# A change to a kernel

A Trainium2 kernel in raw Bass. Each change is traced through the code before it is run; then its result is given, and at the end why.

## The inputs

From the reference program:

~~~python
kernel_name = 'mk_conv_preact_d2_conv_nhwc256_r2_291665'
_drawn_inputs = setup_inputs
def setup_inputs(seed: int=0):
    np.random.seed(seed)
    _w = jnp.asarray
    def _rec_inputs():
        import jax
        import jax.numpy as jnp
        _gk = jax.random.key(seed)
        x = 7.22e-05 + 1 * jax.random.normal(jax.random.fold_in(_gk, 1), (32, 32, 32, 128), jnp.float32)
        return x
    x = _rec_inputs()
    def _L0_conv_setup():
        import jax, jax.numpy as jnp
        import numpy as np
        B, V, H, CIN, S = (32, 32, 32, 128, 128)
        key = jax.random.key(seed)
        k1, k2 = jax.random.split(key)
        x = jax.random.normal(k1, (B, V, H, CIN), dtype=jnp.float32)
        accumulators = jax.random.uniform(k2, (V, H, CIN, S), dtype=jnp.float32, minval=0.1, maxval=1.1)
        return {'x': x, 'accumulators': accumulators}
    _L0_conv_all = _L0_conv_setup()
    _L0_conv_in = {k: v for k, v in _L0_conv_all.items() if k in ('accumulators',)}
    del _L0_conv_all
    def _L1_conv_setup():
        import jax, jax.numpy as jnp
        import numpy as np
        NEG_SLOPE = 0.01
        LN_EPS = 1e-05
        L2_EPS = 1e-12
        key = jax.random.key(seed)
        ks = jax.random.split(key, 8)
        B, T, N, C = (16, 32, 32, 128)
        local_feat = jax.random.normal(ks[0], (B, T, N, C), dtype=jnp.float32)
        global_feat = jax.random.normal(ks[1], (B, C), dtype=jnp.float32)
        pos = jax.random.normal(ks[2], (B, T * N, 3), dtype=jnp.float32)
        adj_w = jax.random.normal(ks[3], (C, C), dtype=jnp.float32) * (1.0 / np.sqrt(C))
        affine_w = jax.random.normal(ks[4], (C, C), dtype=jnp.float32) * np.sqrt(2.0 / C)
        affine_b = jnp.zeros((C,), dtype=jnp.float32)
        ln_g = jnp.ones((C,), dtype=jnp.float32)
        ln_b = jnp.zeros((C,), dtype=jnp.float32)
        return {'local_feat': local_feat, 'global_feat': global_feat, 'pos': pos, 'adj_w': adj_w, 'affine_w': affine_w, 'affine_b': affine_b, 'ln_g': ln_g, 'ln_b': ln_b}
    _L1_conv_all = _L1_conv_setup()
    _L1_conv_in = {k: v for k, v in _L1_conv_all.items() if k in ('global_feat', 'pos', 'adj_w', 'affine_w', 'affine_b', 'ln_g', 'ln_b')}
    del _L1_conv_all
    return {'x': x, 'L0_conv_accumulators': _L0_conv_in['accumulators'], 'L1_conv_global_feat': _L1_conv_in['global_feat'], 'L1_conv_pos': _L1_conv_in['pos'], 'L1_conv_adj_w': _L1_conv_in['adj_w'], 'L1_conv_affine_w': _L1_conv_in['affine_w'], 'L1_conv_affine_b': _L1_conv_in['affine_b'], 'L1_conv_ln_g': _L1_conv_in['ln_g'], 'L1_conv_ln_b': _L1_conv_in['ln_b']}
def setup_inputs(seed=0):
    import zlib
    import numpy as np
    out = dict(_drawn_inputs(seed))
    spreads = {'L1_conv_affine_b': (0.0, 0.1), 'L1_conv_ln_g': (1.0, 0.2), 'L1_conv_ln_b': (0.0, 0.1)}
    factors = {}
    for name, (base, spread) in spreads.items():
        noise = np.random.default_rng([zlib.crc32(name.encode()), seed]).standard_normal(out[name].shape)
        drawn = base * np.exp(spread * noise) if base else spread * noise
        out[name] = jnp.asarray(drawn.astype(out[name].dtype))
    for name, factor in factors.items():
        out[name] = (out[name] * factor).astype(out[name].dtype)
    return out
~~~

## The kernel

This version passes the check below. Parts that the changes do not touch are left out, as marked.

~~~python
from contextlib import ExitStack
import concourse.bass as bass
import numpy as np
from concourse import mybir
F32 = mybir.dt.float32
F32R = mybir.dt.float32r
I32 = mybir.dt.int32
ALU = mybir.AluOpType
ACT = mybir.ActivationFunctionType
AX = mybir.AxisListType
P = 128
B = 32
NPOS = 1024
C = 128
G = 32
GC = C // G
GN_EPS, LN_EPS, NORM_MIN, SLOPE, SHARP = 1e-5, 1e-5, 1e-12, 0.01, 5.0
# ... lines 18 to 20 left out
CP = Q * CJ
NCH = NPOS // CP
GP = 128
GCH = GP // CP
NGR = NPOS // GP
WS = 4
LOADS = 16
# ... lines 28 to 33 stand in the diff
UN = 2 * TT
RING = 4
LAG = 4
PAIRS = 3
AWAY = 5
BACK = 9
CAST = (3, 7, 11, 14)
QR = NPOS // Q
QH = HW // Q
def casts_before(g):
    return (g // UN) * len(CAST) + sum(k < g % UN for k in CAST)
def build(nc, x, acc, adj_w, aff_w, aff_b, ln_g, ln_b, out, norm_rows, factor_rows):
    ctx = ExitStack()
    with ctx:
        def sem(name):
            return ctx.enter_context(nc.semaphore(name))
        def sb(name, shape, dt=F32, c=ctx):
            return c.enter_context(nc.sbuf_tensor(name, shape, dt))
        X = sb("X", [P, B, NPOS])
# ... lines 53 to 57 left out
        ones = sb("ones", [P, 32])
        Whi = sb("Whi", [P, C], F32R)
        Wlo = sb("Wlo", [P, C], F32R)
        lbc = sb("lbc", [P, 1])
        lb01 = sb("lb01", [P, 1])
        RS = sb("RS", [P, B])
        NB = sb("NB", [P, B])
        flag = sb("flag", [1, 1], I32)
        l0 = ExitStack()
        Wt = sb("Wt", [P, WS, CP, C], c=l0)
# ... lines 68 to 73 stand in the diff
        aff_sb = sb("aff_sb", [P, C], c=tmp)
        bB = sb("bB", [P, P], c=tmp)
        gB = sb("gB", [P, C], c=tmp)
        squares = sb("squares", [P, C], c=tmp)
        bcol = sb("bcol", [P, 1], c=tmp)
# ... lines 79 to 91 stand in the diff
        l1 = ExitStack()
        ZB = sb("ZB", [P, NPOS], c=l1)
        SQ = sb("SQ", [P, NPOS], c=l1)
        nTh = sb("nTh", [P, 2, NPOS], F32R, l1)
        nTl = sb("nTl", [P, 2, NPOS], F32R, l1)
        uTh = sb("uTh", [P, 3, HW], F32R, l1)
        uTl = sb("uTl", [P, 3, HW], F32R, l1)
        hh = sb("hh", [P, 4, HT, C], F32R, l1)
        hl = sb("hl", [P, 4, HT, C], F32R, l1)
        Ph = sb("Ph", [P, RING, HW], F32R, l1)
        Pl = sb("Pl", [P, RING, HW], F32R, l1)
        OpF = sb("OpF", [P, 2, HW], c=l1)
        n2x = sb("n2x", [P, QR], c=l1)
        n2y = sb("n2y", [P, QR], c=l1)
        n2a = sb("n2a", [P, QR], c=l1)
        qy = sb("qy", [P, QH], c=l1)
        qa = sb("qa", [P, QH], c=l1)
        gmx = sb("gmx", [P, 1], c=l1)
        gnm = sb("gnm", [P, 1], c=l1)
        l1.close()
        room = [X[:, B - AWAY + i, :] for i in range(AWAY)]
        ZT = [ZB[:, :], room[0]]
        pairs = [OpF[:, :, :]] + [r.rearrange("p (t c) -> p t c", t=2) for r in room[1:PAIRS]]
        hf = room[3].rearrange("p (e c) -> p e c", e=2)
        qys = [qy[:, :], room[4][:, 0:QH]]
        Op, F = OpF[:, 0, :], OpF[:, 1, :]
        GT = OpF[:, :, :].rearrange("p t c -> p (t c)")
# ... lines 119 to 124 stand in the diff
        W0, W1 = PS[:, 6, :], PS[:, 7, :]
        params_loaded = sem("params_loaded")
# ... lines 127 to 130 left out
        bound_summed = sem("bound_summed")
        flag_ready = sem("flag_ready")
# ... lines 133 to 138 stand in the diff
        exps_ready = sem("exps_ready")
        products_ready = sem("products_ready")
# ... lines 141 to 143 left out
        x_added = sem("x_added")
        spilled = [sem(f"spilled{i}") for i in range(AWAY)]
# ... lines 146 to 148 left out
        z_ready = sem("z_ready")
# ... lines 150 to 154 left out
        rn_loaded = sem("rn_loaded")
        nT_ready = sem("nT_ready")
        nTh_ready = sem("nTh_ready")
        nTl_ready = sem("nTl_ready")
# ... lines 159 to 163 left out
        hh_ready = sem("hh_ready")
        hl_ready = sem("hl_ready")
# ... lines 166 to 201 left out
        GD_TILE, GA_TILE, GP_TILE = 3, 1, 3
        GD_PREP, GA_PREP, GP_PREP = 18, 3, 5
        GD_FIN, GA_FIN, GP_FIN = 9, 2, 2
# ... lines 205 to 209 left out
        def _(sp):
# ... lines 211 to 213 left out
            for t, v in ((bcol, aff_b), (lbc, ln_b)):
                sp.dma_start(t[:, :], v.rearrange("(c o) -> c o", o=1)).then_inc(params_loaded, 16)
            for i in range(LOADS):
                sp.dma_start(X[:, i * IPL:(i + 1) * IPL, :],
                             x[:, i * IPL:(i + 1) * IPL, :]).then_inc(image_loaded[i], 16)
            for ch in range(NCH):
                if ch >= WS:
                    sp.wait_ge(products_ready, ch - WS + 1)
                sp.dma_start(Wt[:, ch % WS, :, :], acc[ch, :, :].rearrange("k (i s) -> k i s", s=C))\
                    .then_inc(weights_loaded[ch % WS], 16)
            def spill(i):
                sp.dma_start(out[B - AWAY + i, :, :], room[i]).then_inc(spilled[i], 16)
            def load_rn(b):
                sp.wait_ge(n2_steps, 3 * (b + 1))
                sp.dma_start(norm_rows[b, :].rearrange("(q n) -> q n", q=Q), n2y[0:P:32, :]).then_inc(n2_kept, 16)
                sp.wait_ge(n2_kept, 16 * (b + 1))
                if b:
                    sp.wait_ge(nTl_ready, b)
                sp.dma_start(SQ[:, :], norm_rows[b:b + 1, :].broadcast_to([P, NPOS])).then_inc(rn_loaded, 16)
            def load_rq(b, e):
                n = 2 * b + e
                sp.wait_ge(q_steps, 3 * (n + 1))
                sp.dma_start(factor_rows[n, :].rearrange("(q n) -> q n", q=Q), qys[e][0:P:32, :]).then_inc(q_kept, 16)
                sp.wait_ge(q_kept, 16 * (n + 1))
                sp.dma_start(fac_of(n), factor_rows[n:n + 1, :].broadcast_to([P, HW])).then_inc(rq_loaded[e], 16)
            def store(b, e):
                sp.wait_ge(residual_added, 2 * b + e + 1)
                sp.dma_start(out[b, :, half(e)], X[:, place(b), half(e)]).then_inc(stored, 16)
# ... lines 242 to 248 stand in the diff
                    if b >= 2:
                        store(b - 2, 0)
                        store(b - 2, 1)
                    if b == BACK:
                        sp.wait_ge(stored, 16 * 2 * (BACK - 1))
                        for i in range(AWAY):
                            sp.wait_ge(spilled[i], 16)
# ... lines 256 to 261 left out
                sp.wait_ge(stored, 16 * 2 * B)
            def general():
                with sp.Fori(0, B) as b:
                    sp.wait_ge(g_dve, b * GD + 5)
                    for q in range(Q):
                        sp.dma_start(SQ[:, q * QR:(q + 1) * QR], broadcast(n2y[32 * q:32 * q + 1, :])).then_inc(g_dma, 16)
                    for e in (0, 1):
                        at = GD_PREP + TT * GD_TILE + e * GD_FIN
                        sp.wait_ge(g_dve, b * GD + (at + 5))
# ... lines 271 to 273 left out
                        sp.wait_ge(g_dve, b * GD + (at + 9))
# ... lines 275 to 284 left out
        def _(pool):
# ... lines 286 to 315 left out
            def unit_tokens(b):
                pool.wait_ge(z_ready, b + 1)
                pool.wait_ge(rn_loaded, 16 * (b + 1))
                pool.tensor_tensor(SQ[:, :], ZT[b % 2], SQ[:, :], ALU.mult).then_inc(nT_ready, 1)
            def tokens_lower(b):
                pool.wait_ge(nTh_ready, b + 1)
                pool.tensor_tensor(nTl[:, b % 2, :], SQ[:, :], nTh[:, b % 2, :].bitcast(F32),
                                   ALU.subtract).then_inc(nTl_ready, 1)
            def values_lower(b, e):
                pool.wait_ge(hh_ready, 2 * b + e + 1)
                s = hslot(b, e)
                pool.tensor_tensor(hl[:, s, :, :].rearrange("p t c -> p (t c)"), hf[:, e, :],
                                   hh[:, s, :, :].rearrange("p t c -> p (t c)").bitcast(F32), ALU.subtract)\
                    .then_inc(hl_ready, 1)
# ... lines 330 to 333 left out
            def add_residual(b, e):
                n = 2 * b + e
                pool.wait_ge(leaky_done, n + 1)
# ... lines 337 to 343 stand in the diff
                        unit_tokens(b + 1)
                    if b >= 2:
                        add_residual(b - 2, 1)
                    if b + 1 < B:
                        values_lower(b + 1, 0)
                        tokens_lower(b + 1)
                        values_lower(b + 1, 1)
# ... lines 351 to 353 left out
            pool.wait_ge(flag_ready, 1)
            bounded = pool.value_load(flag[0:1, 0:1], min_val=0, max_val=1)
# ... lines 356 to 372 stand in the diff
                                   bias=NB[:, b:b + 1], scale=RS[:, b:b + 1]).then_inc(exps_ready, 1)
            def logs(c):
                act.wait_ge(products_ready, c + 1)
                if c >= 2:
# ... lines 377 to 385 stand in the diff
                if g + 1 < NGR:
                    if i == 0 and g:
# ... lines 388 to 400 stand in the diff
                    act.wait_ge(returned, 16 * AWAY)
                act.activation(ZT[b % 2], X[:, place(b), :], ACT.Square, bias=NB[:, b:b + 1], scale=RS[:, b:b + 1])\
                    .then_inc(sq_ready, 1)
            def norm_roots(b):
                act.wait_ge(n2_clamped, b + 1)
                act.activation(n2a[:, :], n2x[:, :], ACT.Ln).then_inc(n2_roots, 1)
                act.wait_ge(n2_roots, 2 * b + 1)
                if b:
                    act.wait_ge(n2_kept, 16 * b)
                act.activation(n2y[:, :], n2a[:, :], ACT.Exp, scale=-0.5).then_inc(n2_roots, 1)
            def tokens_upper(b):
                act.wait_ge(nT_ready, b + 1)
                act.activation(nTh[:, b % 2, :], SQ[:, :], ACT.Copy).then_inc(nTh_ready, 1)
            def queries_upper(b, e):
                act.wait_ge(queries_made, 2 * b + e + 1)
                if b and e == 0:
                    act.wait_ge(logits_ready, UN * (b - 1) + TT)
                act.activation(uTh[:, uslot(b, e), :], W0, ACT.Copy).then_inc(uTh_ready, 1)
            def values_upper(b, e):
                act.wait_ge(hf_ready, 2 * b + e + 1)
                if b >= 2:
                    act.wait_ge(attended, UN * (b - 2) + TT + HT * (e + 1))
                act.activation(hh[:, hslot(b, e), :, :].rearrange("p t c -> p (t c)"), hf[:, e, :], ACT.Copy)\
                    .then_inc(hh_ready, 1)
            def weights(b, k):
# ... lines 426 to 428 left out
                if k not in CAST:
                    if g >= RING:
                        act.wait_ge(attended, g - RING + 1)
                    act.activation(Ph[:, g % RING, :], sl, ACT.Exp, scale=SHARP)
                act.activation(sl, sl, ACT.Exp, scale=SHARP).then_inc(weights_ready, 1)
            def take_output(b, e):
                n = 2 * b + e
                act.wait_ge(attended, UN * b + (e + 1) * TT)
                if n >= PAIRS:
                    act.wait_ge(residual_added, n - PAIRS + 1)
                elif n:
                    act.wait_ge(spilled[n], 16)
                act.activation(out_of(n), OO[e], ACT.Copy).then_inc(output_taken, 1)
                act.activation(fac_of(n), OO[e], ACT.Square).then_inc(output_taken, 1)
            def deviation_roots(b, e):
                n = 2 * b + e
                act.wait_ge(q_made, n + 1)
                if n:
                    act.wait_ge(q_steps, 3 * n)
                act.activation(qa[:, :], (W0, W1)[e][:, 0:QH], ACT.Ln).then_inc(q_roots, 1)
# ... lines 449 to 451 left out
                elif e:
                    act.wait_ge(spilled[4], 16)
                act.activation(qys[e], qa[:, :], ACT.Exp, scale=-0.5).then_inc(q_roots, 1)
            def shift_rows(b, e):
# ... lines 456 to 478 stand in the diff
                        if k == 7 and b + 2 < B:
# ... lines 480 to 495 stand in the diff
                    act.activation(SQ[:, :], ZB[:, :], ACT.Square).then_inc(g_act, 1)
                    act.wait_ge(g_dve, d + 2)
                    act.activation(n2a[:, :], n2x[:, :], ACT.Ln).then_inc(g_act, 1)
                    act.wait_ge(g_act, a + 2)
                    act.activation(n2y[:, :], n2a[:, :], ACT.Exp, scale=-0.5).then_inc(g_act, 1)
                    for t in range(TT):
                        act.wait_ge(g_dve, d + (GD_PREP + t * GD_TILE + 2))
                        act.activation(ZB[:, :], PS[:, 0:2, :].rearrange("p a c -> p (a c)"), ACT.Exp,
                                       bias=gnm[:, :], scale=SHARP).then_inc(g_act, 1)
                    for e in (0, 1):
                        at = GP_PREP + TT * GP_TILE + e * GP_FIN
                        act.wait_ge(g_pe, p + (at + 1))
                        act.activation(qa[:, :], W1[:, 0:QH], ACT.Ln).then_inc(g_act, 1)
                        act.wait_ge(g_act, a + (GA_PREP + TT * GA_TILE + e * GA_FIN + 1))
                        act.activation(qy[:, :], qa[:, :], ACT.Exp, scale=-0.5).then_inc(g_act, 1)
            act.wait_ge(flag_ready, 1)
# ... lines 512 to 517 left out
        def _(dve):
# ... lines 519 to 521 left out
            dve.tensor_scalar(bB[:, :], ident[:, :], 0.0, bcol[:, :], ALU.mult, ALU.add).then_inc(setup_steps, 1)
# ... lines 523 to 526 left out
            dve.tensor_tensor(Wlo[:, :], adj_sb[:, :], Whi[:, :].bitcast(F32), ALU.subtract).then_inc(setup_steps, 1)
# ... lines 528 to 535 left out
            dve.tensor_scalar(flag[0:1, 0:1], SETUP[0:1, 3 * C:3 * C + 1], SHARP**4, LIMIT**4, ALU.mult, ALU.is_le)\
                .then_inc(flag_ready, 1)
# ... lines 538 to 586 stand in the diff
                dve.wait_ge(transposed, c + 1)
                xc = X[:, :, c * CP:(c + 1) * CP].rearrange("p b (q j) -> p b q j", j=CJ)
                dve.tensor_tensor(xc, TR[c % 2].rearrange("p (j q b) -> p b q j", j=CJ, q=Q), xc, ALU.add)\
                    .then_inc(x_added, 1)
                m, i = divmod(c, per)
                if m:
                    if i == 0:
                        dve.wait_ge(x_added, per * m)
# ... lines 595 to 604 stand in the diff
                    .then_inc(z_ready, 1)
            def clamp(b):
                dve.wait_ge(n2_made, b + 1)
                dve.tensor_scalar(n2x[:, :], W0[:, 0:QR], NORM_MIN**2, None, ALU.max).then_inc(n2_clamped, 1)
            def inverse_norms(b):
                dve.wait_ge(n2_roots, 2 * b + 2)
                dve.scalar_tensor_tensor(out=n2a[:, :], in0=n2x[:, :], scalar=-0.5, in1=n2y[:, :], op0=ALU.mult,
                                         op1=ALU.mult).then_inc(n2_steps, 1)
                dve.wait_ge(n2_steps, 3 * b + 1)
                dve.tensor_tensor(n2a[:, :], n2a[:, :], n2y[:, :], ALU.mult).then_inc(n2_steps, 1)
                dve.wait_ge(n2_steps, 3 * b + 2)
                dve.scalar_tensor_tensor(out=n2y[:, :], in0=n2a[:, :], scalar=1.5, in1=n2y[:, :], op0=ALU.add,
                                         op1=ALU.mult).then_inc(n2_steps, 1)
            def queries_lower(b, e):
                dve.wait_ge(uTh_ready, 2 * b + e + 1)
                dve.tensor_tensor(uTl[:, uslot(b, e), :], W0, uTh[:, uslot(b, e), :].bitcast(F32), ALU.subtract)\
                    .then_inc(uTl_ready, 1)
            def values_full(b, e):
                dve.wait_ge(values_made, 2 * b + e + 1)
                if b:
                    dve.wait_ge(hl_ready, 2 * (b - 1) + e + 1)
                elif e == 0:
                    dve.wait_ge(spilled[3], 16)
                dve.tensor_tensor(hf[:, e, :].rearrange("p (t c) -> p t c", c=C), W1.rearrange("p (t c) -> p t c", c=C),
                                  b1[:, :].unsqueeze(1).broadcast_to([P, HT, C]), ALU.add).then_inc(hf_ready, 1)
# ... lines 630 to 640 left out
            def inverse_deviations(b, e):
# ... lines 642 to 649 left out
                dve.scalar_tensor_tensor(out=y, in0=qa[:, :], scalar=1.5, in1=y, op0=ALU.add,
                                         op1=ALU.mult).then_inc(q_steps, 1)
            def leaky(b, e):
                n = 2 * b + e
# ... lines 654 to 669 stand in the diff
                        if k == 6 and b + 2 < B:
                            clamp(b + 2)
                            tokens(b + 2)
                        if k == 7 and 1 <= b <= B:
# ... lines 674 to 682 stand in the diff
            def general():
                with dve.Fori(0, B) as b:
                    d, p, a = b * GD, b * GPE, b * GA
                    xb = X[:, bass.ds(b, 1), :].rearrange("c o n -> c (o n)")
                    def step(i):
                        dve.wait_ge(g_dve, d + i)
                    dve.tensor_scalar(ZB[:, :], xb, RS[:, bass.ds(b, 1)], NB[:, bass.ds(b, 1)], ALU.mult, ALU.add)\
# ... lines 690 to 701 left out
                    dve.tensor_tensor(GT, ZB[:, :], SQ[:, :], ALU.mult).then_inc(g_dve, 1)
                    step(6)
                    dve.tensor_copy(nTh[:, 0, :], GT).then_inc(g_dve, 1)
# ... lines 705 to 722 left out
                    for t in range(TT):
                        at, pt = GD_PREP + t * GD_TILE, GP_PREP + t * GP_TILE
# ... lines 725 to 730 left out
                    for e in (0, 1):
                        at, pt = GD_PREP + TT * GD_TILE + e * GD_FIN, GP_PREP + TT * GP_TILE + e * GP_FIN
# ... lines 733 to 750 left out
                        dve.tensor_scalar(F[:, :], F[:, :], lbc[:, :], None, ALU.add).then_inc(g_dve, 1)
                        step(at + 7)
                        dve.scalar_tensor_tensor(out=F[:, :], in0=F[:, :], scalar=SLOPE, in1=F[:, :], op0=ALU.mult,
                                                 op1=ALU.max).then_inc(g_dve, 1)
                        step(at + 8)
                        xv = X[:, bass.ds(b, 1), half(e)].rearrange("c o n -> c (o n)")
                        dve.tensor_tensor(xv, xv, F[:, :], ALU.add).then_inc(g_dve, 1)
            dve.wait_ge(flag_ready, 1)
            bounded = dve.value_load(flag[0:1, 0:1], min_val=0, max_val=1)
# ... lines 760 to 766 stand in the diff
            pe.wait_ge(consts_made, NCONST)
            pe.wait_ge(params_loaded, 16 * 5)
# ... lines 769 to 771 left out
            pe.wait_ge(setup_steps, 10)
            pe.matmul(SETUP[:, 2 * C:3 * C], adj_sb[:, :], adj_sb[:, :], start=True, stop=True)\
# ... lines 774 to 785 stand in the diff
                if c >= 2:
                    pe.wait_ge(logs_ready, c - 1)
                for q in range(Q):
                    pe.matmul(PS[32 * q:32 * q + 32, 2 * u + 1, :], ones[:, :],
# ... lines 790 to 801 left out
            def transposes(c):
                u = c % 2
                pe.wait_ge(diff_ready, c + 1)
                if c >= 2:
                    pe.wait_ge(x_added, c - 1)
# ... lines 807 to 809 left out
            for c in range(NCH + 2):
                if c < NCH:
                    sums(c)
                if c >= 2:
# ... lines 814 to 820 stand in the diff
                return pe.matmul(out_, ll, rh, start=False, stop=stop)
# ... lines 822 to 836 left out
            def norms(b):
                pe.wait_ge(sq_ready, b + 1)
                if b >= 3:
                    pe.wait_ge(q_steps, 3 * (2 * (b - 3)) + 1)
                elif b == 2:
                    pe.wait_ge(uTl_ready, 2)
                elif b == 1:
                    pe.wait_ge(n2_clamped, 1)
                norms_into(W0, ZT[b % 2]).then_inc(n2_made, 1)
            def queries(b, e):
                if e:
                    pe.wait_ge(uTl_ready, 2 * b + 1)
                else:
                    pe.wait_ge(nTl_ready, b + 1)
                    if b + 1 < B:
                        pe.wait_ge(n2_clamped, b + 2)
                    else:
                        pe.wait_ge(q_steps, 3 * (2 * (b - 2)) + 1)
                h = half(e)
                three(W0, Whi[:, :], Wlo[:, :], nTh[:, b % 2, h], nTl[:, b % 2, h]).then_inc(queries_made, 1)
            def values(b, e):
                if e:
                    pe.wait_ge(hf_ready, 2 * b + 1)
                else:
                    pe.wait_ge(z_ready, b + 1)
                    if b >= 3:
                        pe.wait_ge(leaky_done, 2 * (b - 3) + 1)
                    elif b:
                        pe.wait_ge(hf_ready, 2 * b)
                values_into(W1, ZT[b % 2], e).then_inc(values_made, 1)
# ... lines 867 to 901 left out
            def rows(b, e):
# ... lines 903 to 905 left out
                    pe.wait_ge(q_steps, 3 * (n + 1) + 1)
# ... lines 907 to 925 stand in the diff
                        if k == 6 and b + 2 < B:
# ... lines 927 to 935 stand in the diff
            def general():
                with pe.Fori(0, B) as b:
                    d, a = b * GD, b * GA
                    pe.wait_ge(g_act, a + 1)
                    norms_into(W1, SQ[:, :]).then_inc(g_pe, 1)
                    pe.wait_ge(g_dve, d + 8)
                    for e, w in ((0, W0), (1, W1)):
                        three(w, Whi[:, :], Wlo[:, :], nTh[:, 0, half(e)], nTl[:, 0, half(e)]).then_inc(g_pe, 1)
# ... lines 944 to 947 left out
                    for t in range(TT):
                        e, q = divmod(t, HT)
                        at = GD_PREP + t * GD_TILE
# ... lines 951 to 957 left out
                        if t:
                            pe.wait_ge(g_dve, d + at)
# ... lines 960 to 963 left out
                        pe.wait_ge(g_dve, d + (at + 3))
# ... lines 965 to 971 left out
                    for e in (0, 1):
                        at = GD_PREP + TT * GD_TILE + e * GD_FIN
                        pe.wait_ge(g_dve, d + (at + 2))
                        deviations_into(W1, F).then_inc(g_pe, 1)
                        pe.wait_ge(g_dve, d + (at + 5))
                        pe.matmul(W0, Bm[:, :], Op[:, :], start=True, stop=True).then_inc(g_pe, 1)
                    pe.wait_ge(g_dve, d + GD)
            pe.wait_ge(flag_ready, 1)
            bounded = pe.value_load(flag[0:1, 0:1], min_val=0, max_val=1)
# ... lines 981 to 986 stand in the diff
    import concourse.bacc as bacc
    from concourse.bass_utils import run_bass_kernel_spmd
    arrays = {
        "x": np.asarray(x).reshape(B, NPOS, C).transpose(2, 0, 1),
        "acc": np.asarray(L0_conv_accumulators).reshape(NCH, CP, C, C).transpose(0, 2, 1, 3).reshape(NCH, C, CP * C),
# ... lines 992 to 1006 left out
~~~

## The check

Each version is built for the chip and then run in the instruction-level simulator with its race detector on. The run must end, and the outputs must be finite and agree with the reference within bounds. A version can fail by a data race, a semaphore race, a deadlock, NaN or inf, wrong values, a read of memory that it has not written, or a refusal by the build. The simulator fills memory that was never written with NaN and refuses most reads of bytes that still belong to an earlier tile. The race detector takes semaphore waits and drains, with what follows from them, as order. Queue order serves between TensorE's matmuls and transposes, except in the row-tile case below; on another engine it does not order a compute instruction's write after an earlier compute instruction's read, whatever the distance. It also counts as data races, when nothing orders them, two engines on one PSUM bank and 32-partition quadrant, reads included; two matmuls from different row tiles of one tiling mode into one bank and quadrant; and two Pool instructions in which different Q7 cores both read or both write the same 16 partitions, the cores being counted from each operand's start partition. A wait on an engine's compute instruction covers its earlier compute instructions. Most reads of SBUF or PSUM bytes last written under another tensor's name are refused, padding included.

## Change 1, to the kernel above

~~~diff
--- before.py
+++ after.py
@@ -28,6 +28,7 @@
 IPL = B // LOADS
 PIECES = (2, 4)
 NS = 12
+BATCHES = ((0, 0, 16), (0, 16, 26), (0, 26, 32), (1, 0, 4), (1, 4, 32))
 TT = NPOS // P
 HW = NPOS // 2
 HT = TT // 2
@@ -68,6 +69,11 @@
         LL = sb("LL", [P, 2, 2, CJ * C], c=l0)
         st = sb("st", [P, B, PIECES[1], 6], c=l0)
         same_group = sb("same_group", [P, P], c=l0)
+        gsum = sb("gsum", [P, B], c=l0)
+        gvar = sb("gvar", [P, B], c=l0)
+        mean = sb("mean", [P, B], c=l0)
+        vv = sb("vv", [P, B], c=l0)
+        yr = sb("yr", [P, B], c=l0)
         tmp = ExitStack()
         H = sb("H", [P, P], c=tmp)
         adj_sb = sb("adj_sb", [P, C], c=tmp)
@@ -79,13 +85,6 @@
         col = sb("col", [P, 1], c=tmp)
         mask = sb("mask", [P, 1], c=tmp)
         dev = sb("dev", [P, B, PIECES[1], 2], c=tmp)
-        gsum = sb("gsum", [P, B], c=tmp)
-        gvar = sb("gvar", [P, B], c=tmp)
-        mean = sb("mean", [P, B], c=tmp)
-        vv = sb("vv", [P, B], c=tmp)
-        lv = sb("lv", [P, B], c=tmp)
-        yr = sb("yr", [P, B], c=tmp)
-        ar = sb("ar", [P, B], c=tmp)
         tmp.close()
         ET = sb("ET", [P, 2, B, GP], c=l0)
         l0.close()
@@ -119,6 +118,7 @@
         PS = ctx.enter_context(nc.psum_tensor("PS", [P, 8, 512], F32))
         TR = [PS[:, i, :] for i in (4, 5)]
         MISC = PS[:, 6, :]
+        LATE = PS[:, 5, :]
         SETUP = PS[:, 7, :]
         SL = [PS[:, i, :] for i in range(RING)]
         OO = [PS[:, i, :] for i in (4, 5)]
@@ -133,6 +133,7 @@
         image_loaded = [sem(f"image_loaded{i}") for i in range(LOADS)]
         weights_loaded = [sem(f"weights_loaded{i}") for i in range(WS)]
         stat_pieces = sem("stat_pieces")
+        away_read = sem("away_read")
         stat_steps = sem("stat_steps")
         stat_sums = sem("stat_sums")
         stat_roots = sem("stat_roots")
@@ -242,7 +243,7 @@
             def bring_back(i):
                 sp.dma_start(X[:, i, :], out[B - AWAY + i, :, :]).then_inc(returned, 16)
             def attention():
-                sp.wait_ge(stat_steps, 2 * NS)
+                sp.wait_ge(x_added, NCH)
                 for i in range(AWAY):
                     spill(i)
                 for b in range(-2, B + 2):
@@ -337,7 +338,9 @@
                 xv = X[:, place(b), half(e)]
                 pool.tensor_tensor(xv, xv, out_of(n), ALU.add).then_inc(residual_added, 1)
             def attention():
-                for b in range(-1, B + 2):
+                for e in (0, 1):
+                    values_lower(0, e)
+                for b in range(B + 2):
                     if b >= 2:
                         add_residual(b - 2, 0)
                     if b + 1 < B:
@@ -356,17 +359,18 @@
             with pool.If(bounded == 1):
                 attention()
             with pool.Else():
-                pool.wait_ge(stat_steps, 2 * NS)
+                pool.wait_ge(stat_steps, 5 * NS)
         @block.scalar
         def _(act):
             act.preload_act_table_set("natural_log_exp_and_others")
             act.wait_ge(setup_products, 3)
             act.activation(squares[:, :], SETUP[:, 2 * C:3 * C], ACT.Square, accum_out=col[:, :]).then_inc(gram_squared, 1)
-            def roots(turn):
-                act.wait_ge(stat_steps, NS * turn + 8)
-                act.activation(lv[:, :], vv[:, :], ACT.Ln).then_inc(stat_roots, 1)
-                act.wait_ge(stat_roots, 2 * turn + 1)
-                act.activation(yr[:, :], lv[:, :], ACT.Exp, scale=-0.5).then_inc(stat_roots, 1)
+            def roots(i):
+                _, lo, hi = BATCHES[i]
+                act.wait_ge(stat_steps, NS * i + 8)
+                act.activation(yr[:, lo:hi], vv[:, lo:hi], ACT.Ln).then_inc(stat_roots, 1)
+                act.wait_ge(stat_roots, 2 * i + 1)
+                act.activation(yr[:, lo:hi], yr[:, lo:hi], ACT.Exp, scale=-0.5).then_inc(stat_roots, 1)
             def exps(g, images):
                 for b in images:
                     act.activation(ET[:, g % 2, b, :], X[:, b, g * GP:(g + 1) * GP], ACT.Exp,
@@ -377,9 +381,11 @@
                     act.wait_ge(transposed, c - 1)
                 u = c % 2
                 act.activation(LL[:, u, :, :], PS[:, 2 * u:2 * u + 2, :], ACT.Ln).then_inc(logs_ready, 1)
-            roots(0)
-            act.wait_ge(stat_steps, NS)
-            exps(0, range(B))
+            act.wait_ge(flag_ready, 1)
+            for i in range(3):
+                roots(i)
+                act.wait_ge(stat_steps, NS * (i + 1))
+                exps(0, range(*BATCHES[i][1:]))
             per = B // GCH
             for c in range(NCH):
                 g, i = divmod(c, GCH)
@@ -388,13 +394,16 @@
                         act.wait_ge(products_ready, GCH * g)
                     exps(g + 1, range(i * per, (i + 1) * per))
                 logs(c)
-            roots(1)
+            roots(3)
             def token_squares(b):
-                if b < 2:
-                    act.wait_ge(stat_steps, 2 * NS)
-                    if b:
-                        act.wait_ge(spilled[0], 16)
+                if b == 0:
+                    act.wait_ge(stat_steps, 4 * NS)
+                elif b == 1:
+                    act.wait_ge(spilled[0], 16)
+                    act.wait_ge(away_read, 1)
                 else:
+                    if b == BATCHES[3][2]:
+                        act.wait_ge(stat_steps, 5 * NS)
                     act.wait_ge(nT_ready, b - 1)
                     act.wait_ge(values_made, 2 * (b - 1))
                 if b == B - AWAY:
@@ -456,23 +465,36 @@
                 n = 2 * b + e
                 act.wait_ge(y_made, n + 1)
                 act.activation(out_of(n), (W1, W0)[e], ACT.Identity, bias=lb01[:, :], scale=SLOPE).then_inc(y_shifted, 1)
+            def opening():
+                token_squares(0)
+                norm_roots(0)
+                token_squares(1)
+                for e in (0, 1):
+                    values_upper(0, e)
+                tokens_upper(0)
+                norm_roots(1)
+                for e in (0, 1):
+                    queries_upper(0, e)
             def attention():
-                for b in range(-2, B + 2):
+                opening()
+                for b in range(B + 2):
                     for k in range(UN):
-                        if 0 <= b < B:
+                        if b < B:
                             weights(b, k)
+                        if k == 2 and b == 0:
+                            roots(4)
                         if k == 0 and b >= 2:
                             shift_rows(b - 2, 1)
-                        if k == 1 and 0 <= b + 1 < B:
+                        if k == 1 and b + 1 < B:
                             values_upper(b + 1, 0)
                         if k == 3:
                             if 1 <= b <= B:
                                 take_output(b - 1, 1)
                                 deviation_roots(b - 1, 0)
-                            if 0 <= b + 1 < B:
+                            if b + 1 < B:
                                 tokens_upper(b + 1)
                         if k == 4:
-                            if 0 <= b + 1 < B:
+                            if b + 1 < B:
                                 values_upper(b + 1, 1)
                             if b + 2 < B:
                                 token_squares(b + 2)
@@ -480,16 +502,17 @@
                             norm_roots(b + 2)
                         if k == 7 and 1 <= b <= B:
                             deviation_roots(b - 1, 1)
-                        if k == 9 and 0 <= b + 1 < B:
+                        if k == 9 and b + 1 < B:
                             queries_upper(b + 1, 0)
-                        if k == 12 and 0 <= b + 1 < B:
+                        if k == 12 and b + 1 < B:
                             queries_upper(b + 1, 1)
-                        if k == 12 and 0 <= b < B:
+                        if k == 12 and b < B:
                             take_output(b, 0)
                         if k == 13 and 1 <= b <= B:
                             shift_rows(b - 1, 0)
             def general():
-                act.wait_ge(stat_steps, 2 * NS)
+                roots(4)
+                act.wait_ge(stat_steps, 5 * NS)
                 with act.Fori(0, B) as b:
                     d, p, a = b * GD, b * GPE, b * GA
                     act.wait_ge(g_dve, d + 1)
@@ -538,49 +561,77 @@
             def piece(turn, m, b):
                 w = NPOS // PIECES[turn]
                 return dve.bn_stats(st[:, b, m, :], X[:, b, m * w:(m + 1) * w])
-            def statistics(turn):
-                pieces = PIECES[turn]
-                parts = st[:, :, 0:pieces, :].rearrange("p b m (e s) -> p b m e s", s=3)
-                d = dev[:, :, 0:pieces, :]
-                at = NS * turn
-                dve.wait_ge(stat_pieces, 1 + turn)
-                dve.tensor_reduce(gsum[:, :], parts[:, :, :, :, 1], AX.XY, ALU.add).then_inc(stat_steps, 1)
-                dve.wait_ge(stat_sums, 2 * turn + 1)
-                dve.tensor_scalar(mean[:, :], MISC[:, 0:B], 1.0 / (2 * pieces * GC), None, ALU.mult)\
+            def parts(i):
+                turn, lo, hi = BATCHES[i]
+                return st[:, lo:hi, 0:PIECES[turn], :].rearrange("p b m (e s) -> p b m e s", s=3)
+            def deviation(i):
+                turn, lo, hi = BATCHES[i]
+                if turn:
+                    return dev[:, lo:hi, :, :]
+                return st[:, lo:hi, 2, 0:4].rearrange("p b (m e) -> p b m e", e=2)
+            def batch_sums(i):
+                _, lo, hi = BATCHES[i]
+                dve.wait_ge(stat_pieces, i + 1)
+                if i:
+                    dve.wait_ge(stat_sums, 2 * i)
+                dve.tensor_reduce(gsum[:, lo:hi], parts(i)[:, :, :, :, 1], AX.XY, ALU.add).then_inc(stat_steps, 1)
+            def batch_squares(i):
+                turn, lo, hi = BATCHES[i]
+                pieces, at, d = PIECES[turn], NS * i, deviation(i)
+                dve.wait_ge(stat_sums, 2 * i + 1)
+                dve.tensor_scalar(mean[:, lo:hi], (LATE if i == 4 else MISC)[:, lo:hi], 1.0 / (2 * pieces * GC), None, ALU.mult)\
                     .then_inc(stat_steps, 1)
                 dve.wait_ge(stat_steps, at + 2)
-                dve.tensor_tensor(d, parts[:, :, :, :, 1],
-                                  mean[:, :].unsqueeze(2).unsqueeze(3).broadcast_to([P, B, pieces, 2]),
+                dve.tensor_tensor(d, parts(i)[:, :, :, :, 1],
+                                  mean[:, lo:hi].unsqueeze(2).unsqueeze(3).broadcast_to([P, hi - lo, pieces, 2]),
                                   ALU.subtract).then_inc(stat_steps, 1)
                 dve.wait_ge(stat_steps, at + 3)
                 dve.tensor_tensor(d, d, d, ALU.mult).then_inc(stat_steps, 1)
                 dve.wait_ge(stat_steps, at + 4)
-                dve.tensor_reduce(gvar[:, :], d, AX.XY, ALU.add).then_inc(stat_steps, 1)
-                dve.tensor_reduce(gsum[:, :], parts[:, :, :, :, 2], AX.XY, ALU.add).then_inc(stat_steps, 1)
+                dve.tensor_reduce(gvar[:, lo:hi], d, AX.XY, ALU.add).then_inc(stat_steps, 1)
+                dve.tensor_reduce(gsum[:, lo:hi], parts(i)[:, :, :, :, 2], AX.XY, ALU.add).then_inc(stat_steps, 1)
                 dve.wait_ge(stat_steps, at + 6)
-                dve.scalar_tensor_tensor(out=gsum[:, :], in0=gvar[:, :], scalar=float(NPOS // (2 * pieces)),
-                                         in1=gsum[:, :], op0=ALU.mult, op1=ALU.add).then_inc(stat_steps, 1)
-                dve.wait_ge(stat_sums, 2 * turn + 2)
-                dve.tensor_scalar(vv[:, :], MISC[:, B:2 * B], 1.0 / (NPOS * GC), GN_EPS, ALU.mult, ALU.add)\
+                dve.scalar_tensor_tensor(out=gsum[:, lo:hi], in0=gvar[:, lo:hi], scalar=float(NPOS // (2 * pieces)),
+                                         in1=gsum[:, lo:hi], op0=ALU.mult, op1=ALU.add).then_inc(stat_steps, 1)
+            def batch_variances(i):
+                _, lo, hi = BATCHES[i]
+                dve.wait_ge(stat_sums, 2 * i + 2)
+                dve.tensor_scalar(vv[:, lo:hi], (LATE if i == 4 else MISC)[:, B + lo:B + hi], 1.0 / (NPOS * GC), GN_EPS, ALU.mult, ALU.add)\
                     .then_inc(stat_steps, 1)
-                dve.wait_ge(stat_roots, 2 * turn + 2)
-                dve.scalar_tensor_tensor(out=ar[:, :], in0=vv[:, :], scalar=-0.5, in1=yr[:, :], op0=ALU.mult,
-                                         op1=ALU.mult).then_inc(stat_steps, 1)
+            def batch_scales(i):
+                _, lo, hi = BATCHES[i]
+                at = NS * i
+                v, y, a = vv[:, lo:hi], yr[:, lo:hi], gvar[:, lo:hi]
+                dve.wait_ge(stat_roots, 2 * i + 2)
+                dve.scalar_tensor_tensor(out=a, in0=v, scalar=-0.5, in1=y, op0=ALU.mult, op1=ALU.mult)\
+                    .then_inc(stat_steps, 1)
                 dve.wait_ge(stat_steps, at + 9)
-                dve.tensor_tensor(ar[:, :], ar[:, :], yr[:, :], ALU.mult).then_inc(stat_steps, 1)
+                dve.tensor_tensor(a, a, y, ALU.mult).then_inc(stat_steps, 1)
                 dve.wait_ge(stat_steps, at + 10)
-                dve.scalar_tensor_tensor(out=RS[:, :], in0=ar[:, :], scalar=1.5, in1=yr[:, :], op0=ALU.add,
-                                         op1=ALU.mult).then_inc(stat_steps, 1)
+                dve.scalar_tensor_tensor(out=RS[:, lo:hi], in0=a, scalar=1.5, in1=y, op0=ALU.add, op1=ALU.mult)\
+                    .then_inc(stat_steps, 1)
                 dve.wait_ge(stat_steps, at + 11)
-                dve.scalar_tensor_tensor(out=NB[:, :], in0=mean[:, :], scalar=-1.0, in1=RS[:, :], op0=ALU.mult,
-                                         op1=ALU.mult).then_inc(stat_steps, 1)
+                dve.scalar_tensor_tensor(out=NB[:, lo:hi], in0=mean[:, lo:hi], scalar=-1.0, in1=RS[:, lo:hi],
+                                         op0=ALU.mult, op1=ALU.mult).then_inc(stat_steps, 1)
             for i in range(LOADS):
                 dve.wait_ge(image_loaded[i], 16)
                 for b in range(i * IPL, (i + 1) * IPL):
                     for m in range(PIECES[0]):
                         done = piece(0, m, b)
-            done.then_inc(stat_pieces, 1)
-            statistics(0)
+                if (i + 1) * IPL in [hi for _, _, hi in BATCHES[0:3]]:
+                    done.then_inc(stat_pieces, 1)
+                for at, batch in ((7, 0), (12, 1)):
+                    if i == at:
+                        batch_sums(batch)
+                    if i == at + 1:
+                        batch_squares(batch)
+                    if i == at + 2:
+                        batch_variances(batch)
+                        batch_scales(batch)
+            batch_sums(2)
+            batch_squares(2)
+            batch_variances(2)
+            batch_scales(2)
             per = NCH // PIECES[1]
             ipc = B // per
             for c in range(NCH):
@@ -595,10 +646,17 @@
                     for b in range(i * ipc, (i + 1) * ipc):
                         piece(1, m - 1, b)
             dve.wait_ge(x_added, NCH)
-            for b in range(B):
-                done = piece(1, PIECES[1] - 1, b)
-            done.then_inc(stat_pieces, 1)
-            statistics(1)
+            def last_pieces(lo, hi):
+                for b in range(lo, hi):
+                    done = piece(1, PIECES[1] - 1, b)
+                return done
+            last_pieces(0, 4).then_inc(stat_pieces, 1)
+            batch_sums(3)
+            last_pieces(B - AWAY, B - AWAY + 2)
+            batch_squares(3)
+            last_pieces(B - AWAY + 2, B).then_inc(away_read, 1)
+            batch_variances(3)
+            batch_scales(3)
             def tokens(b):
                 dve.wait_ge(n2_made, b + 1)
                 dve.tensor_scalar(ZT[b % 2], X[:, place(b), :], RS[:, b:b + 1], NB[:, b:b + 1], ALU.mult, ALU.add)\
@@ -654,16 +712,49 @@
                 dve.wait_ge(y_shifted, n + 1)
                 dve.scalar_tensor_tensor(out=out_of(n), in0=(W1, W0)[e], scalar=lbc[:, :], in1=out_of(n), op0=ALU.add,
                                          op1=ALU.max).then_inc(leaky_done, 1)
+            def first_tokens():
+                dve.wait_ge(z_ready, 1)
+                dve.wait_ge(rn_loaded, 16)
+                dve.tensor_tensor(SQ[:, :], ZT[0], SQ[:, :], ALU.mult).then_inc(nT_ready, 1)
+            def first_tokens_lower():
+                dve.wait_ge(nTh_ready, 1)
+                dve.tensor_tensor(nTl[:, 0, :], SQ[:, :], nTh[:, 0, :].bitcast(F32), ALU.subtract).then_inc(nTl_ready, 1)
+            def opening():
+                last_pieces(4, 8)
+                clamp(0)
+                tokens(0)
+                last_pieces(8, 10)
+                inverse_norms(0)
+                last_pieces(10, 16)
+                values_full(0, 0)
+                last_pieces(16, 20)
+                values_full(0, 1)
+                clamp(1)
+                tokens(1)
+                first_tokens()
+                last_pieces(20, 22)
+                first_tokens_lower()
+                inverse_norms(1)
+                queries_lower(0, 0)
+                last_pieces(22, B - AWAY).then_inc(stat_pieces, 1)
+                batch_sums(4)
+                queries_lower(0, 1)
+                batch_squares(4)
             def attention():
-                for b in range(-2, B + 2):
+                opening()
+                for b in range(B + 2):
                     for k in range(UN):
-                        if 0 <= b < B:
+                        if b < B:
                             weights(b, k)
-                        if k == 0 and 0 <= b + 1 < B:
+                        if k == 1 and b == 0:
+                            batch_variances(4)
+                        if k == 3 and b == 0:
+                            batch_scales(4)
+                        if k == 0 and b + 1 < B:
                             values_full(b + 1, 0)
                         if k == 0 and b >= 2:
                             leaky(b - 2, 1)
-                        if k == 3 and 0 <= b + 1 < B:
+                        if k == 3 and b + 1 < B:
                             values_full(b + 1, 1)
                         if k == 4 and 1 <= b <= B:
                             inverse_deviations(b - 1, 0)
@@ -674,9 +765,9 @@
                             inverse_deviations(b - 1, 1)
                         if k == 8 and b + 2 < B:
                             inverse_norms(b + 2)
-                        if k == 9 and 0 <= b + 1 < B:
+                        if k == 9 and b + 1 < B:
                             queries_lower(b + 1, 0)
-                        if k == 12 and 0 <= b + 1 < B:
+                        if k == 12 and b + 1 < B:
                             queries_lower(b + 1, 1)
                         if k == 13 and 1 <= b <= B:
                             leaky(b - 1, 0)
@@ -760,7 +851,12 @@
             with dve.If(bounded == 1):
                 attention()
             with dve.Else():
-                dve.wait_ge(stat_steps, 2 * NS)
+                last_pieces(4, B - AWAY).then_inc(stat_pieces, 1)
+                batch_sums(4)
+                batch_squares(4)
+                batch_variances(4)
+                batch_scales(4)
+                dve.wait_ge(stat_steps, 5 * NS)
                 general()
         @block.tensor
         def _(pe):
@@ -774,12 +870,14 @@
                 .then_inc(setup_products, 1)
             pe.wait_ge(gram_squared, 1)
             pe.matmul(SETUP[0:32, 3 * C:3 * C + 1], ones[:, :], col[:, :], start=True, stop=True).then_inc(bound_summed, 1)
-            def sum_groups(turn):
-                for h, step in enumerate((1, 7)):
-                    pe.wait_ge(stat_steps, NS * turn + step)
-                    pe.matmul(MISC[:, h * B:(h + 1) * B], same_group[:, :], gsum[:, :], start=True, stop=True)\
-                        .then_inc(stat_sums, 1)
-            sum_groups(0)
+            def sum_groups(i, h):
+                _, lo, hi = BATCHES[i]
+                pe.wait_ge(stat_steps, NS * i + (1, 7)[h])
+                pe.matmul((LATE if i == 4 else MISC)[:, h * B + lo:h * B + hi], same_group[:, :], gsum[:, lo:hi], start=True, stop=True)\
+                    .then_inc(stat_sums, 1)
+            for i in range(3):
+                for h in (0, 1):
+                    sum_groups(i, h)
             def sums(c):
                 u, slot = c % 2, c % WS
                 pe.wait_ge(weights_loaded[slot], 16 * (c // WS + 1))
@@ -814,7 +912,8 @@
                     transposes(c - 2)
                 if c < NCH:
                     products(c)
-            sum_groups(1)
+            for h in (0, 1):
+                sum_groups(3, h)
             def three(out_, lh, ll, rh, rl, start=True, stop=True):
                 pe.matmul(out_, lh, rh, start=start, stop=False)
                 pe.matmul(out_, lh, rl, start=False, stop=False)
@@ -907,19 +1006,30 @@
                 elif b + 2 < B:
                     pe.wait_ge(uTl_ready, 2 * (b + 2) + 2)
                 pe.matmul((W1, W0)[e], Bm[:, :], fac_of(n), start=True, stop=True).then_inc(y_made, 1)
+            def opening():
+                norms(0)
+                for e in (0, 1):
+                    values(0, e)
+                norms(1)
+                queries(0, 0)
+                sum_groups(4, 0)
+                queries(0, 1)
             def attention():
-                for b in range(-2, B + 2):
+                opening()
+                for b in range(B + 2):
                     for k in range(UN):
                         g = UN * b + k - LAG
                         if 0 <= g < UN * B:
                             attend(g)
-                        if 0 <= b < B:
+                        if b < B:
                             logits(b, k)
-                        if k == 0 and 0 <= b + 1 < B:
+                        if k == 1 and b == 0:
+                            sum_groups(4, 1)
+                        if k == 0 and b + 1 < B:
                             values(b + 1, 0)
                         if k == 0 and b >= 2:
                             rows(b - 2, 1)
-                        if k == 3 and 0 <= b + 1 < B:
+                        if k == 3 and b + 1 < B:
                             values(b + 1, 1)
                         if k == 3 and 1 <= b <= B:
                             deviations(b - 1, 0)
@@ -927,9 +1037,9 @@
                             norms(b + 2)
                         if k == 7 and 1 <= b <= B:
                             deviations(b - 1, 1)
-                        if k == 9 and 0 <= b + 1 < B:
+                        if k == 9 and b + 1 < B:
                             queries(b + 1, 0)
-                        if k == 12 and 0 <= b + 1 < B:
+                        if k == 12 and b + 1 < B:
                             queries(b + 1, 1)
                         if k == 13 and 1 <= b <= B:
                             rows(b - 1, 0)
@@ -981,6 +1091,8 @@
             with pe.If(bounded == 1):
                 attention()
             with pe.Else():
+                for h in (0, 1):
+                    sum_groups(4, h)
                 general()
 def kernel(x, L0_conv_accumulators, L1_conv_global_feat, L1_conv_pos, L1_conv_adj_w, L1_conv_affine_w,
            L1_conv_affine_b, L1_conv_ln_g, L1_conv_ln_b):
~~~

### Trace

1. Hunks in order.
- `BATCHES` adds five statistics batches. `gsum, gvar, mean, vv, yr` move from `tmp` to `l0`; `lv` and `ar` go; `dev` stays in `tmp`.
- `LATE` names PSUM bank 5; semaphore `away_read` is new.
- SP: spills wait on `x_added` 64. Pool: `values_lower(0, e)` is issued first, and the b = -1 trip goes.
- ACT: `roots(i)` runs per batch in place in `yr`; `exps(0, ...)` runs per batch; `token_squares` gets new waits; `opening` is added; `roots(4)` sits at b = 0, k = 2.
- DVE: the statistics are split per batch; batch 3 comes before attention and batch 4 in `opening` and the first units.
- PE: `sum_groups(i, h)`, with batch 4 in `opening` and at k = 1. The Else branches finish batch 4.

2. Counts. Each batch makes 12 `stat_steps`: sum 1, mean 2, deviation 3, square 4, two reduces 5 and 6, combine 7, variance 8, scales 9 to 12. PE waits at 12i+1 and 12i+7, and ACT at 12i+8. `stat_sums` reaches 2i+2 and `stat_roots` 2i+2. `stat_pieces` is raised when `(i + 1) * IPL` with IPL = 2 is 16, 26 and 32, then by `last_pieces(0, 4)` and `last_pieces(22, B - AWAY)`. That is 5, matching `stat_pieces, i + 1`. Counts close.

3. Does turn 0 clash with `ET`? `ET` overlies `tmp`, and batch 0's exps run while batches 1 and 2 compute. Their deviations go into `st[:, lo:hi, 2, 0:4]`, and the other scratch is now in `l0`. ACT also waits `flag_ready`, so the setup chain ending in the flag comes first. Piece 2 of `st` is rewritten only in turn 1. No clash appears here.

4. Is every last-piece read of a spilled image done before the room is overwritten? The rooms are images 27 to 31. `ZT[1]` is room 0, and `token_squares(1)` waits `away_read` 1, raised by `last_pieces(B - AWAY + 2, B)`. A wait on an engine's compute instruction covers its earlier compute instructions, so the reads of 27 and 28 are covered. `hf` is room 3, written by DVE after `spilled[3]`; its order against the earlier `bn_stats` reads on DVE follows from `values_made`, through PE waiting `z_ready`, which DVE raised later than those reads. This closes.

5. Deadlock in the opening: PE norms(0) follows ACT squares(0); DVE clamp(0) and tokens(0) release values(0,0); ACT norm_roots(0) feeds inverse_norms(0), then SP's load and `first_tokens`. PE values(0,1) waits `hf_ready` 1; norms(1) waits `n2_clamped` 1. DVE clamp(1) needs squares(1), issued before `values_upper`. queries(0,0) waits `nTl_ready` 1 and `n2_clamped` 2, both given. sum_groups(4,0) waits `stat_steps` 49, given by batch_sums(4) after queries_lower(0,0). No cycle.

6. Batch 4 now works in `l0` and `tmp` scratch while `l1` tensors are live. Offsets are needed. `LL` is filled from two 512-column banks, so CJ = 4. `n2y[0:P:32, :]` gives Q = 4, so CP = 16. From the common base of `l0` and `l1`, in bytes:
- `Wt` 0 to 32768, `LL` to 40960, `st` to 44032, `same_group` to 44544.
- `gsum` to 44672, `gvar` to 44800, `mean` to 44928, `vv` to 45056, `yr` to 45184.
- `tmp`: six 512-byte tensors to 48256, then `bcol, col, mask`; `dev` is about 48268 to 49292 (a little later if small tensors are padded).
- `l1`: `ZB` to 4096, `SQ` to 8192, `nTh` to 16384, `nTl` to 24576, `uTh` to 30720, `uTl` to 36864, `hh` to 45056, `hl` to 53248.

7. Do `uTl` and below touch live scratch? They end at 36864, inside `LL`, whose last use precedes the `x_added` 64 chain. Closed.

8. Does `hh` destroy `st` or the small tensors? Slots are 2048 bytes. `hslot` is left out. The `attended` wait in `values_upper` shows reuse every second image, so images 0 and 1 take different slots. If image 0 has slots 0 and 1, it ends at 40960, just below `st`. `values_upper(1, 0)` waits `hf_ready` 3, which DVE raises after `batch_squares(4)` has read `st`. `values_upper(1, 1)` waits `hf_ready` 4, raised by `values_full(1, 1)`, issued after `batch_scales(4)` at k = 3. The `hh` side is ordered.

9. Does `hl` destroy `dev` or `yr`? With the same slots, `hl` slot 0 is 45056 to 47104 and contains `yr`. Slot 1 is 47104 to 49152 and contains most of `dev`. Pool issues at once:
`for e in (0, 1): values_lower(0, e)`
Each waits only `hh_ready` e+1. DVE, in `batch_squares(4)`, writes `d` = `dev[:, 4:32, :, :]`, beginning 128 bytes into `dev`, about 48396, inside slot 1. Before that write DVE waits `stat_sums` 9. That comes from PE `sum_groups(4, 0)`, behind `queries(0, 0)`.

10. Does any chain from there include Pool's write? `queries(0, 0)` waits `nTl_ready` 1 and `n2_clamped` 2. The first `nTl_ready` is now DVE's own `first_tokens_lower`, and `nT_ready` 1 is DVE's too. ACT's `tokens_upper(0)` and `queries_upper(0, e)` wait `nT_ready` and `queries_made`. `hl_ready` is waited on by DVE only in `values_full(1, e)`, after `batch_squares(4)`. So Pool's write of `hl` slot 1 and DVE's write of `dev` have no order.

11. Likewise `roots(4)` writes `yr[:, 4:32]`, at 45072 to 45184, over `hl` slot 0. Its `stat_steps` 56 wait comes after `values_full(1, 0)` on DVE, which waits `hl_ready` 1, so Pool's slot 0 write is ordered before it. PE still needs slot 0 for image 0 in the later attends (16 units, lagging by 4), so those bytes are overwritten before use.

12. Would another `hslot` rescue it? If image 0 took slots 2 and 3, `hh` would cover `st` in the opening. `values_upper(0, 0)` waits `hf_ready` 1 and would write while DVE still runs `last_pieces(16, 20)` into `st`. Either way a clash remains, so the omitted line does not decide it.

13. Space: the `l0` peak becomes 45184 + 32768 = 77952 against about 77832 for `l1`, a growth of about 120 bytes. X takes 131072. The remaining persistent tensors are partly omitted, so the total against about 212992 cannot be formed.

14. PSUM: `LATE` columns 0 to 63 of bank 5 are written by PE and read by DVE at `stat_sums` 9 and 10. Bank 5 is `OO[1]`, first used from unit 8, after k = 3. DVE's read for the variances comes before its `weights(0, 2)`, which later units depend on in part. This looks clear.

15. Ranking: the unordered `hl`/`dev` writes of steps 9 and 10 come first, in the opening. The overwritten `hl` words, which PE would read under another name, come later. A space refusal is possible but not shown. The forecast is a data race between Pool's `values_lower(0, 1)` and DVE's `batch_squares(4)`.

Verdict before the run: it fails with a data race (chance of passing: 10 in 100).

### Result

The version failed with a data race.

~~~text
RaceCondition: Single-core race (core 0)
WRITE(dev) without proper synchronization with prior op WRITE(hl) which is Pool instruction #85, but this WRITE is only synchronized with Pool instructions through #83.
Prior Instruction I-1001 :  PL TensorTensor wait:S[hh_ready]>=2 out=[dt.float32r@hl_set+512:[[2048, 128], [1, 512]]] in=[dt.float32@X_set+31232:[[32768, 128], [1, 512]], dt.float32@hh_set+512:[[2048, 128], [1, 512]]] op=AluOpType.subtract  update:S[hl_ready]++1
Current Instruction I-5840 : DVE TensorTensor wait:S[stat_steps]>=50 out=[dt.float32@dev_set+32:[[256, 128], [1, 224]]] in=[dt.float32@st_set+97:[[768, 128], [3, 224]], dt.float32@mean_set+4:[[32, 128], [1, 28], [0, 4], [0, 2]]] op=AluOpType.subtract  update:S[stat_steps]++1
~~~

## Trying a fix

Steps 9 and 10 found it: Pool #85 is `values_lower(0, 1)`, writing `hl_set+512`; DVE I-5840 writes `dev_set+32`, synchronized only through #83. Batch 4 needs deviation scratch outside `hl`. Step 11's `yr` has the same slip, so both move into `st` counts and `RS`.

~~~diff
--- before.py
+++ after.py
@@ -74,5 +74,4 @@
         mean = sb("mean", [P, B], c=l0)
         vv = sb("vv", [P, B], c=l0)
-        yr = sb("yr", [P, B], c=l0)
         tmp = ExitStack()
         H = sb("H", [P, P], c=tmp)
@@ -85,5 +84,4 @@
         col = sb("col", [P, 1], c=tmp)
         mask = sb("mask", [P, 1], c=tmp)
-        dev = sb("dev", [P, B, PIECES[1], 2], c=tmp)
         tmp.close()
         ET = sb("ET", [P, 2, B, GP], c=l0)
@@ -369,7 +367,7 @@
                 _, lo, hi = BATCHES[i]
                 act.wait_ge(stat_steps, NS * i + 8)
-                act.activation(yr[:, lo:hi], vv[:, lo:hi], ACT.Ln).then_inc(stat_roots, 1)
+                act.activation(RS[:, lo:hi], vv[:, lo:hi], ACT.Ln).then_inc(stat_roots, 1)
                 act.wait_ge(stat_roots, 2 * i + 1)
-                act.activation(yr[:, lo:hi], yr[:, lo:hi], ACT.Exp, scale=-0.5).then_inc(stat_roots, 1)
+                act.activation(RS[:, lo:hi], RS[:, lo:hi], ACT.Exp, scale=-0.5).then_inc(stat_roots, 1)
             def exps(g, images):
                 for b in images:
@@ -568,5 +566,5 @@
                 turn, lo, hi = BATCHES[i]
                 if turn:
-                    return dev[:, lo:hi, :, :]
+                    return parts(i)[:, :, :, :, 0]
                 return st[:, lo:hi, 2, 0:4].rearrange("p b (m e) -> p b m e", e=2)
             def batch_sums(i):
@@ -602,5 +600,5 @@
                 _, lo, hi = BATCHES[i]
                 at = NS * i
-                v, y, a = vv[:, lo:hi], yr[:, lo:hi], gvar[:, lo:hi]
+                v, y, a = vv[:, lo:hi], RS[:, lo:hi], gvar[:, lo:hi]
                 dve.wait_ge(stat_roots, 2 * i + 2)
                 dve.scalar_tensor_tensor(out=a, in0=v, scalar=-0.5, in1=y, op0=ALU.mult, op1=ALU.mult)\
~~~

Deviations reuse the unread count fields of `st`, which `hh` overwrites only after `hf_ready` 3. Roots use `RS` columns, idle until their batch ends; old exps precede `x_added` 64. The remaining `l0` scratch ends at 45056, where `hl` begins, and the `l0` peak falls to 77824. Counts stay. The risks are an omitted reader of `RS`, an omitted line that shifts the offsets, and a later race in the first units that this one hid. Chance of passing: 77 in 100.

The patched version passed the check.

The pass bears out both moves together; neither was run alone, and the patched version was not run on a chip. It cures the fault by moving the deviations off the bytes of `hl`, with no wait added, and keeps the five batches and the opening; only the `st` count fields, which no printed line reads, are given up. The `st` fields still lie under `hh` slots 2 and 3, so they are safe by the order of step 8, and that rests on the left-out `hslot` giving those slots to image 1. That the old exps precede `x_added` 64 rests in part on left-out lines.

## Why change 1 failed

The rule, from the check and the message: two accesses to the same bytes from different engines, at least one of them a write, under whatever names, need an order that waits or drains make. In the passing kernel all statistics ended before attention, behind `stat_steps` 2 * NS.

A chip would be harmed: the Trainium skill's architecture overview calls unsynced access a real hazard. If Pool's write lands first, live `hl` values are lost; if it lands after DVE's writes but before the reduce, deviations are lost (not run).

The trace in hindsight. The forecast was right. Steps 9 and 10 decided it.

Step 10 says "`hl_ready` is waited on by DVE only in `values_full(1, e)`". The wait stands in `values_full(b, e)` for every b from 1; b = 1 is merely the first, so the finding stands.

Step 11's "overwritten before use" is not shown for unit 0, whose attend lines are left out; a later reuse of slot 0 is likely. No run showed this second fault by itself, and the patched version has no `yr` left to cause it.

The message settles `hslot(0, 1)` as 1, which steps 8 and 9 assumed, and makes step 12's alternative moot. Step 14 rests partly on unseen waits, and its columns are really 4 to 31 and 36 to 63, since batch 4 starts at image 4; that changes nothing in its argument. Space, open in step 13, did not stop the build.

To carry over. When a phase's tail moves into the next phase and the two phases' buffers overlay, place each scratch tensor still read or written in bytes, and for every new tensor on those bytes, other engines' included, look for an order that puts the scratch tensor's last use before the new tensor's first write. An order the other way round, as in step 11, ends the race between the two writes but destroys new values that are still needed.
